# A change to a kernel

A Trainium2 kernel in Tile for eight cores. Each change is traced through the code before it is run; then its result is given, and at the end why.

## The inputs

From the reference program:

~~~python
kernel_name = 'mk_rec_standalone_d1_rec_cafcfc'
_drawn_inputs = setup_float32
def setup_float32(seed: int = 0):
    np.random.seed(seed)
    _w = jnp.asarray
    def _rec_inputs():
        import jax
        import jax.numpy as jnp
        _rk = jax.random.key(0)
        r_cin_inputs = 7.22013e-05 + 1.00017 * jax.random.normal(jax.random.fold_in(_rk, 1), (1024, 32, 64), jnp.float32)
        return r_cin_inputs
    r_cin_inputs = _rec_inputs()
    def _L0_rec_setup():
        import jax, jax.numpy as jnp
        import numpy as np
        FIELD = 32
        DIM = 64
        LAYER_SIZE = (128, 128)
        def _cin(x, weights, biases):
            B, F, D = x.shape
            hidden = x
            finals = []
            n_layers = len(weights)
            for i, (w, b) in enumerate(zip(weights, biases)):
                size = w.shape[0]
                z = jnp.einsum('bhd,bfd->bhfd', hidden, x).reshape(B, hidden.shape[1] * F, D)
                y = jnp.einsum('bcd,oc->bod', z, w) + b[None, :, None]
                y = jax.nn.relu(y)
                if i != n_layers - 1:
                    hidden, direct = (y[:, :size // 2, :], y[:, size // 2:, :])
                else:
                    direct = y
                finals.append(direct)
            return jnp.concatenate(finals, axis=1).sum(-1)
        key = jax.random.key(0)
        ks = jax.random.split(key, 5)
        B = 4096
        x = jax.random.normal(ks[0], (B, FIELD, DIM), dtype=jnp.float32)
        field_nums = [FIELD]
        params = {}
        for i, size in enumerate(LAYER_SIZE):
            in_ch = field_nums[-1] * field_nums[0]
            fan = 1.0 / np.sqrt(in_ch)
            params[f'w{i}'] = jax.random.uniform(ks[1 + 2 * i % 4], (size, in_ch), minval=-fan, maxval=fan, dtype=jnp.float32)
            params[f'b{i}'] = jax.random.uniform(ks[2 + 2 * i % 4], (size,), minval=-fan, maxval=fan, dtype=jnp.float32)
            field_nums.append(size // 2)
        return {'cin_inputs': x, 'w0': params['w0'], 'b0': params['b0'], 'w1': params['w1'], 'b1': params['b1']}
    _L0_rec_all = _L0_rec_setup()
    _L0_rec_in = {k: v for k, v in _L0_rec_all.items() if k in ('w0', 'b0', 'w1', 'b1', )}
    del _L0_rec_all
    return {
        "r_cin_inputs": r_cin_inputs,
        "L0_rec_w0": _L0_rec_in["w0"],
        "L0_rec_b0": _L0_rec_in["b0"],
        "L0_rec_w1": _L0_rec_in["w1"],
        "L0_rec_b1": _L0_rec_in["b1"],
    }
def setup_float32(seed=0):
    import zlib
    import numpy as np
    out = dict(_drawn_inputs(seed))
    spreads = {}
    factors = {}
    for name, (base, spread) in spreads.items():
        noise = np.random.default_rng([zlib.crc32(name.encode()), seed]).standard_normal(out[name].shape)
        drawn = base * np.exp(spread * noise) if base else spread * noise
        out[name] = jnp.asarray(drawn.astype(out[name].dtype))
    for name, factor in factors.items():
        out[name] = (out[name] * factor).astype(out[name].dtype)
    return out
def setup_inputs():
    return {k: jnp.asarray(v).astype(jnp.bfloat16) for k, v in setup_float32(0).items()}
~~~

## The kernel

This version passes the check below.

~~~python
import concourse.bass as bass
import concourse.tile as tile
from concourse import mybir
from concourse.masks import make_identity
ACT = mybir.ActivationFunctionType
ALU = mybir.AluOpType
ENG = mybir.EngineType
BF = mybir.dt.bfloat16
F32 = mybir.dt.float32
F = 32
D = 64
BLK = 512
HALF = 64
NR = [4, 4, 8, 16, 16, 8, 4, 4]
R0 = [sum(NR[:u]) for u in range(len(NR))]
NE = 56
def input_shard_spec():
    return {"r_cin_inputs": (("core_a", "core_b", "hbm"), None, None)}
def view(t, offset, dims):
    return bass.AP(t.tensor, t.offset + offset, dims)
def pitch(t):
    return t.ap[0][0]
def pieces(u):
    n = max(1, NR[u] // 8)
    return n, NR[u] * D // n
def kernel(tc, ins, outs):
    nc = tc.nc
    x = ins["r_cin_inputs"]
    w0, b0 = ins["L0_rec_w0"], ins["L0_rec_b0"]
    w1, b1 = ins["L0_rec_w1"], ins["L0_rec_b1"]
    out = outs[0]
    with (
        nc.allow_low_precision(reason="the sum over d stays fp32 in the engine; its one store is the bf16 output"),
        tc.sbuf_pool(name="const", bufs=1) as cst,
        tc.sbuf_pool(name="xa", bufs=2) as xa,
        tc.sbuf_pool(name="z", bufs=2) as zp,
        tc.sbuf_pool(name="h", bufs=2) as hp,
        tc.psum_pool(name="ps1", bufs=2) as ps1,
        tc.psum_pool(name="ps2", bufs=2) as ps2,
        tc.psum_pool(name="pst", bufs=2) as pst,
        tc.tile_pool(name="dram", bufs=1, space=bass.MemoryType.DRAM) as dram,
        tc.manual_schedule(engines={ENG.SP, ENG.PE, ENG.Activation, ENG.DVE, ENG.Pool}),
    ):
        scratch, loads, squares, prods, hiddens, hid, direct = {}, {}, {}, {}, {}, {}, {}
        def spread(u, engines):
            n = NR[u]
            xd = dram.tile([48, 2, n * D], BF, name="xd%d" % u)
            eng = iter(engines)
            for f0, fn in ((0, 32), (32, 16)):
                for h in range(2):
                    r0 = HALF * h + R0[u]
                    next(eng).dma_start(
                        out=xd[f0:f0 + fn, h, :].rearrange("f (b d) -> f b d", d=D),
                        in_=x[r0:r0 + n, 0:fn, :].rearrange("b f d -> f b d"))
            scratch[u] = xd
        def load(u, engines):
            W = NR[u] * D
            xd = scratch[u][:].rearrange("f h n -> f (h n)")
            row = pitch(xd)
            A = xa.tile([128, 2, W], BF, name="A%d" % u, tag="A", bufs=3)
            B = xa.tile([128, 4, 2, W], BF, name="B%d" % u, tag="B", bufs=3)
            eng = iter(engines)
            next(eng).dma_start(out=A[:].rearrange("p h n -> p (h n)"),
                                in_=view(xd, 0, [[row, F], [0, 4], [1, 2 * W]]))
            for k in range(4):
                next(eng).dma_start(out=B[:, k].rearrange("p h n -> p (h n)"),
                                    in_=view(xd, (4 * k + 1) * row, [[row, F], [row, 4], [1, 2 * W]]))
            n, w = pieces(u)
            XQ = xa.tile([128, BLK], BF, name="XQ")
            SQ = xa.tile([128, BLK], BF, name="SQ")
            next(eng).dma_start(out=XQ[0:64 * n, 0:w],
                                in_=view(xd, 0, [[w, 2 * n], [row, F], [1, w]]))
            loads[u] = A, B
            squares[u] = XQ, SQ
        def square(u):
            XQ, SQ = squares[u]
            n, w = pieces(u)
            nc.scalar.activation(SQ[0:64 * n, 0:w], XQ[0:64 * n, 0:w], ACT.Square)
        def products1(u, fine=False):
            A, B = loads[u]
            n, w = pieces(u)
            prods[u] = []
            for i in range(n):
                z = zp.tile([128, 4, 2, w], BF, name="z1", tag="z1", bufs=3)
                cols = slice(w * i, w * i + w)
                for k0, kn in ([(k, 1) for k in range(4)] if fine else [(0, 4)]):
                    nc.vector.tensor_tensor(
                        out=z[:, k0:k0 + kn],
                        in0=A[:, :, cols].unsqueeze(1).to_broadcast([128, kn, 2, w]),
                        in1=B[:, k0:k0 + kn, :, cols], op=ALU.mult)
                prods[u].append(z)
        def matmuls1(u):
            SQ = squares[u][1]
            n, w = pieces(u)
            psH = [ps1.tile([128, BLK], F32, name="psH") for i in range(n)]
            psD = [ps1.tile([128, BLK], F32, name="psD") for i in range(n)]
            for i in range(n):
                for k in range(4):
                    for half, pp in ((0, psH[i]), (1, psD[i])):
                        for h in range(2):
                            nc.tensor.matmul(
                                pp[64 * h:64 * h + 64, 0:w],
                                lhsT=w0T[:, k, 64 * half:64 * half + 64],
                                rhs=prods[u][i][:, k, h, :], start=(k == 0), stop=False,
                                tile_position=(0, 64 * h))
            for half, ps in ((0, psH), (1, psD)):
                for q in range(2 * n):
                    h, i = divmod(q, n)
                    nc.tensor.matmul(
                        ps[i][64 * h:64 * h + 64, 0:w],
                        lhsT=w0T[32 * q:32 * q + 32, 4, 64 * half:64 * half + 64],
                        rhs=SQ[32 * q:32 * q + 32, 0:w], start=False, stop=True,
                        tile_position=(32 * q, 64 * h))
            direct[u] = psD
            hiddens[u] = psH
        def relu1(u, i):
            n, w = pieces(u)
            Hs = hp.tile([128, w], BF, name="Hs", tag="Hs", bufs=3)
            nc.scalar.activation(Hs[:], hiddens[u][i][:, 0:w], ACT.Relu, bias=b0h[:])
            hid[u, i] = Hs
        def replicate(u, i, engines):
            n, w = pieces(u)
            hv = hid[u, i][:]
            ph = pitch(hv)
            H = hp.tile([128, 2, 4, w], BF, name="H", tag="H", bufs=4)
            eng = iter(engines)
            for h in range(2):
                for t, row, f0, fn in ((0, 0, 0, 32), (1, 32, 0, 32), (2, 16, 0, 32),
                                       (3, 48, 0, 16), (3, 0, 16, 16)):
                    next(eng).dma_start(
                        out=H[4 * f0:4 * (f0 + fn), h, t, :],
                        in_=view(hv, (64 * h + row) * ph, [[ph, fn], [0, 4], [1, w]]))
            hid[u, i] = H
        def sums(acc, rows, bias, r, col):
            junk = hp.tile([128, BLK], BF, name="junk", bufs=1)
            for j in range(rows):
                nc.scalar.activation(
                    junk[:, D * j:D * j + D], acc[:, D * j:D * j + D], ACT.Relu, bias=bias[:],
                    accum_out=r[:, col + j:col + j + 1])
        def column(u, i):
            n, w = pieces(u)
            c = R0[u] + (w // D) * i
            return (1, c - NE) if c >= NE else (0, c)
        def sums1(u, i):
            n, w = pieces(u)
            late, col = column(u, i)
            sums(direct[u][i], w // D, b0d, res1[late], col)
        def layer2(u, i, h, fine=False):
            A, B = loads[u]
            n, w = pieces(u)
            acc = ps2.tile([128, BLK], F32, name="acc")
            for t in (0, 2):
                z = zp.tile([128, 2, 4, w], BF, name="z2", tag="z2", bufs=5)
                for t0, tn in ((0, 1), (1, 1)) if fine else ((0, 2),):
                    nc.vector.tensor_tensor(
                        out=z[:, t0:t0 + tn],
                        in0=hid[u, i][:, h, t + t0:t + t0 + tn, :].unsqueeze(2).to_broadcast([128, tn, 4, w]),
                        in1=B[:, :, h, w * i:w * i + w].unsqueeze(1).to_broadcast([128, tn, 4, w]), op=ALU.mult)
                for tt in range(2):
                    for k in range(4):
                        c = 4 * (t + tt) + k
                        nc.tensor.matmul(acc[:, 0:w], lhsT=w1T[:, c, :], rhs=z[:, tt, k, :],
                                         start=(c == 0), stop=(c == 15))
            late, col = column(u, i)
            return lambda: sums(acc, w // D, b1t, res2[late][:, h], col)
        def transposed(r1, r2, rows, name):
            pt = pst.tile([rows, 3, 128], BF, name="pt")
            nc.tensor.transpose(pt[:, 0, :], r1[:], ident[:])
            for h in range(2):
                nc.tensor.transpose(pt[:, 1 + h, :], r2[:, h, :], ident[:])
            return pt
        def gather(pt, rows, r0, name, copy):
            mine = cst.tile([rows, 2, 192], BF, name="mine" + name)
            copy(mine[:, :, 0:64], pt[:, 0, :].rearrange("p (h o) -> p h o", h=2))
            copy(mine[:, :, 64:192], pt[:, 1:3, :])
            every = cst.tile([rows, 8, 2, 192], BF, name="every" + name)
            with tc.collective(replica_groups=[list(range(8))], shared_outs=[every[:]], sems=1) as cc:
                (recv,) = cc.sems
                cc.remote_dma_broadcast_einops(
                    every[:].rearrange("p r h o -> p r (h o)"), mine[:].rearrange("p h o -> p (h o)"),
                    remote_sem=recv, repeat="R p f -> S p R f")
                cc.wait_inc(recv, 16, acquire=[every[:]])
            nc.sync.dma_start(
                out=out.rearrange("(rh b) o -> b rh o", b=HALF)[r0:r0 + rows],
                in_=every[:].rearrange("p r h o -> p (r h) o"))
        def act_copy(o, i):
            nc.scalar.activation(o, i, ACT.Copy)
        S, P, C = nc.sync, nc.gpsimd, nc.scalar
        spread(0, (S, C, P, S))
        w0s = cst.tile([128, F, F], BF, name="w0s")
        C.dma_start(out=w0s[:].rearrange("o h f -> o (h f)"), in_=w0[:, :])
        w1s = cst.tile([128, 2 * F, F], BF, name="w1s")
        P.dma_start(out=w1s[:].rearrange("o h f -> o (h f)"), in_=w1[:, :])
        spread(1, (S, S, S, S))
        warm = cst.tile([128, 1], F32, name="warm")
        nc.vector.memset(warm[:], 0.0)
        act_copy(warm[:], warm[:])
        ident = cst.tile([128, 128], BF, name="ident")
        make_identity(nc, ident[:])
        load(0, (C, S, C, S, C, S))
        b0h = cst.tile([128, 1], BF, name="b0h")
        b0d = cst.tile([128, 1], BF, name="b0d")
        b1t = cst.tile([128, 1], BF, name="b1t")
        P.dma_start(out=b0h[0:64, :], in_=b0[0:64].unsqueeze(1))
        P.dma_start(out=b0h[64:128, :], in_=b0[0:64].unsqueeze(1))
        P.dma_start(out=b0d[0:64, :], in_=b0[64:128].unsqueeze(1))
        P.dma_start(out=b0d[64:128, :], in_=b0[64:128].unsqueeze(1))
        P.dma_start(out=b1t[:, :], in_=b1[:].unsqueeze(1))
        spread(2, (P,) * 4)
        load(1, (S,) * 6)
        w0e = zp.tile([128, F, 48], BF, name="w0e", tag="z2", bufs=5)
        w0f = w0s[:].rearrange("o h f -> o f h")
        nc.vector.tensor_add(out=w0e[:, :, 0:32], in0=w0s[:], in1=w0f)
        nc.vector.tensor_add(out=w0e[:, :, 32:48], in0=w0s[:, :, 0:16], in1=w0f[:, :, 0:16])
        we, p0 = w0e[:], pitch(w0e[:])
        twice = view(we, 16, [[p0, 128], [49, F]])
        nc.vector.tensor_scalar_mul(twice, twice, 0.5)
        w0g = cst.tile([128, 5, 128], BF, name="w0g")
        nc.vector.tensor_copy(w0g[:, 0:4].rearrange("o k (f q) -> o k f q", q=4),
                              view(we, 1, [[p0, 128], [4, 4], [49, F], [1, 4]]))
        nc.vector.tensor_copy(w0g[:, 4].rearrange("o (q f) -> o q f", q=4),
                              view(w0s[:], 0, [[pitch(w0s[:]), 128], [0, 4], [F + 1, F]]))
        w0T = cst.tile([128, 5, 128], BF, name="w0T")
        pt0 = pst.tile([128, 8, 128], BF, name="pt")
        for k in range(5):
            nc.tensor.transpose(pt0[:, k, :], w0g[:, k], ident[:])
        act_copy(w0T[:], pt0[:, 0:5, :])
        square(0)
        products1(0, fine=True)
        w1e = zp.tile([128, 2 * F, 48], BF, name="w1e", tag="z2", bufs=5)
        nc.vector.tensor_copy(w1e[:, :, 0:32], w1s[:])
        nc.vector.tensor_copy(w1e[:, :, 32:48], w1s[:, :, 0:16])
        p1 = pitch(w1e[:])
        w1g = zp.tile([128, 16, 128], BF, name="w1g", tag="z2", bufs=5)
        w1T = cst.tile([128, 16, 128], BF, name="w1T")
        for t, row, f0, fn in ((0, 0, 0, 32), (1, 32, 0, 32), (2, 16, 0, 32), (3, 48, 0, 16), (3, 0, 16, 16)):
            nc.vector.tensor_copy(
                w1g[:, 4 * t:4 * t + 4].rearrange("o k (f q) -> o k f q", q=4)[:, :, f0:f0 + fn],
                view(w1e[:], 48 * row + f0 + 1, [[p1, 128], [4, 4], [49, fn], [1, 4]]))
        res1 = [cst.tile([128, NE], BF, name="res1e"), cst.tile([128, HALF - NE], BF, name="res1l")]
        res2 = [cst.tile([128, 2, NE], BF, name="res2e"), cst.tile([128, 2, HALF - NE], BF, name="res2l")]
        matmuls1(0)
        relu1(0, 0)
        replicate(0, 0, (S, C, S, C, S, C, S, C, S, C))
        for t in range(2):
            pt = pst.tile([128, 8, 128], BF, name="pt")
            for k in range(8):
                nc.tensor.transpose(pt[:, k, :], w1g[:, 8 * t + k], ident[:])
            act_copy(w1T[:, 8 * t:8 * t + 8, :], pt[:])
        products1(1)
        square(1)
        matmuls1(1)
        relu1(1, 0)
        load(2, (S,) * 6)
        replicate(1, 0, (P,) * 10)
        spread(3, (P,) * 4)
        sums1(0, 0)
        products1(2)
        square(2)
        matmuls1(2)
        relu1(2, 0)
        load(3, (S,) * 6)
        replicate(2, 0, (S,) * 10)
        spread(4, (P,) * 4)
        sums1(1, 0)
        s = layer2(0, 0, 0, True); s()
        s = layer2(0, 0, 1); s()
        sums1(2, 0)
        s = layer2(1, 0, 0); s()
        s = layer2(1, 0, 1); s()
        square(3)
        s = layer2(2, 0, 0)
        products1(3)
        s()
        matmuls1(3)
        relu1(3, 0)
        relu1(3, 1)
        replicate(3, 0, (S, S, P, P, P, S, S, P, P, P))
        replicate(3, 1, (S, S, P, P, P, S, S, P, P, P))
        load(4, (S,) * 6)
        spread(5, (P,) * 4)
        s = layer2(2, 0, 1); s()
        sums1(3, 0)
        s = layer2(3, 0, 0); s()
        sums1(3, 1)
        s = layer2(3, 0, 1); s()
        square(4)
        s = layer2(3, 1, 0)
        products1(4)
        s()
        matmuls1(4)
        relu1(4, 0)
        relu1(4, 1)
        replicate(4, 0, (S, S, P, P, P, S, S, P, P, P))
        replicate(4, 1, (S, S, P, P, P, S, S, P, P, P))
        load(5, (S,) * 6)
        spread(6, (P,) * 4)
        spread(7, (P,) * 4)
        s = layer2(3, 1, 1); s()
        sums1(4, 0)
        s = layer2(4, 0, 0); s()
        sums1(4, 1)
        square(5)
        s = layer2(4, 0, 1)
        products1(5)
        s()
        matmuls1(5)
        relu1(5, 0)
        replicate(5, 0, (S, S, P, P, P, S, S, P, P, P))
        load(6, (S,) * 6)
        load(7, (S,) * 6)
        s = layer2(4, 1, 0); s()
        sums1(5, 0)
        square(6)
        s = layer2(4, 1, 1)
        products1(6)
        s()
        matmuls1(6)
        relu1(6, 0)
        replicate(6, 0, (S, S, P, P, P, S, S, P, P, P))
        square(7)
        s = layer2(5, 0, 0)
        products1(7)
        s()
        matmuls1(7)
        relu1(7, 0)
        replicate(7, 0, (S, S, P, P, P, S, S, P, P, P))
        s = layer2(5, 0, 1); s()
        sums1(6, 0)
        sums1(7, 0)
        s = layer2(6, 0, 0)
        pt = transposed(res1[0], res2[0], NE, "e")
        gather(pt, NE, 0, "e", act_copy)
        s()
        s = layer2(6, 0, 1); s()
        s = layer2(7, 0, 0); s()
        s = layer2(7, 0, 1); s()
        pt = transposed(res1[1], res2[1], HALF - NE, "l")
        gather(pt, HALF - NE, NE, "l", nc.vector.tensor_copy)
~~~

## The check

Each version is built for the chip and then run in the instruction-level simulator with its race detector on. The run must end, and the outputs must be finite and agree with the reference within bounds. A version can fail by a data race, a semaphore race, a deadlock, NaN or inf, wrong values, a read of memory that it has not written, or a refusal by the build. The simulator fills memory that was never written with NaN and refuses most reads of bytes that still belong to an earlier tile. Tile gives a tile its slot at its first write; tiles of one tag take their slots in the order in which the code first writes them, while other ready work may be reordered; a deadlock over slots is found when the kernel is built. The race detector takes semaphore waits and drains, with what follows from them, as order. Queue order serves between TensorE's matmuls and transposes, except in the row-tile case below; on another engine it does not order a compute instruction's write after an earlier compute instruction's read, whatever the distance. It also counts as data races, when nothing orders them, two engines on one PSUM bank and 32-partition quadrant, reads included; two matmuls from different row tiles of one tiling mode into one bank and quadrant; and two Pool instructions in which different Q7 cores both read or both write the same 16 partitions, the cores being counted from each operand's start partition. A wait on an engine's compute instruction covers its earlier compute instructions. Most reads of SBUF or PSUM bytes last written under another tensor's name are refused, padding included.

## Change 1, to the kernel above

~~~diff
--- before.py
+++ after.py
@@ -11,9 +11,9 @@
 D = 64
 BLK = 512
 HALF = 64
-NR = [4, 4, 8, 16, 16, 8, 4, 4]
+NR = [4, 8, 8, 16, 16, 8, 4]
 R0 = [sum(NR[:u]) for u in range(len(NR))]
-NE = 56
+NE = 52
 def input_shard_spec():
     return {"r_cin_inputs": (("core_a", "core_b", "hbm"), None, None)}
 def view(t, offset, dims):
@@ -115,21 +115,22 @@
             hiddens[u] = psH
         def relu1(u, i):
             n, w = pieces(u)
-            Hs = hp.tile([128, w], BF, name="Hs", tag="Hs", bufs=3)
-            nc.scalar.activation(Hs[:], hiddens[u][i][:, 0:w], ACT.Relu, bias=b0h[:])
+            Hs = hp.tile([64, 2, w], BF, name="Hs", tag="Hs", bufs=3)
+            for h in range(2):
+                p = slice(64 * h, 64 * h + 64)
+                nc.scalar.activation(Hs[:, h], hiddens[u][i][p, 0:w], ACT.Relu, bias=b0h[p])
             hid[u, i] = Hs
         def replicate(u, i, engines):
             n, w = pieces(u)
-            hv = hid[u, i][:]
+            hv = hid[u, i][:].rearrange("p h n -> p (h n)")
             ph = pitch(hv)
-            H = hp.tile([128, 2, 4, w], BF, name="H", tag="H", bufs=4)
+            H = hp.tile([128, 4, 2, w], BF, name="H", tag="H", bufs=4)
             eng = iter(engines)
-            for h in range(2):
-                for t, row, f0, fn in ((0, 0, 0, 32), (1, 32, 0, 32), (2, 16, 0, 32),
-                                       (3, 48, 0, 16), (3, 0, 16, 16)):
-                    next(eng).dma_start(
-                        out=H[4 * f0:4 * (f0 + fn), h, t, :],
-                        in_=view(hv, (64 * h + row) * ph, [[ph, fn], [0, 4], [1, w]]))
+            for t, row, f0, fn in ((0, 0, 0, 32), (1, 32, 0, 32), (2, 16, 0, 32),
+                                   (3, 48, 0, 16), (3, 0, 16, 16)):
+                next(eng).dma_start(
+                    out=H[4 * f0:4 * (f0 + fn), t].rearrange("p h n -> p (h n)"),
+                    in_=view(hv, row * ph, [[ph, fn], [0, 4], [1, 2 * w]]))
             hid[u, i] = H
         def sums(acc, rows, bias, r, col):
             junk = hp.tile([128, BLK], BF, name="junk", bufs=1)
@@ -154,7 +155,7 @@
                 for t0, tn in ((0, 1), (1, 1)) if fine else ((0, 2),):
                     nc.vector.tensor_tensor(
                         out=z[:, t0:t0 + tn],
-                        in0=hid[u, i][:, h, t + t0:t + t0 + tn, :].unsqueeze(2).to_broadcast([128, tn, 4, w]),
+                        in0=hid[u, i][:, t + t0:t + t0 + tn, h, :].unsqueeze(2).to_broadcast([128, tn, 4, w]),
                         in1=B[:, :, h, w * i:w * i + w].unsqueeze(1).to_broadcast([128, tn, 4, w]), op=ALU.mult)
                 for tt in range(2):
                     for k in range(4):
@@ -186,18 +187,19 @@
         def act_copy(o, i):
             nc.scalar.activation(o, i, ACT.Copy)
         S, P, C = nc.sync, nc.gpsimd, nc.scalar
-        spread(0, (S, C, P, S))
+        spread(0, (S, C, P, P))
         w0s = cst.tile([128, F, F], BF, name="w0s")
-        C.dma_start(out=w0s[:].rearrange("o h f -> o (h f)"), in_=w0[:, :])
+        S.dma_start(out=w0s[:].rearrange("o h f -> o (h f)"), in_=w0[:, :])
         w1s = cst.tile([128, 2 * F, F], BF, name="w1s")
         P.dma_start(out=w1s[:].rearrange("o h f -> o (h f)"), in_=w1[:, :])
-        spread(1, (S, S, S, S))
+        ident = cst.tile([128, 128], BF, name="ident")
+        make_identity(nc, ident[:])
+        spread(1, (P, P, P, P))
         warm = cst.tile([128, 1], F32, name="warm")
         nc.vector.memset(warm[:], 0.0)
         act_copy(warm[:], warm[:])
-        ident = cst.tile([128, 128], BF, name="ident")
-        make_identity(nc, ident[:])
-        load(0, (C, S, C, S, C, S))
+        load(0, (S, S, S, P, P, S))
+        load(1, (S,) * 6)
         b0h = cst.tile([128, 1], BF, name="b0h")
         b0d = cst.tile([128, 1], BF, name="b0d")
         b1t = cst.tile([128, 1], BF, name="b1t")
@@ -207,7 +209,6 @@
         P.dma_start(out=b0d[64:128, :], in_=b0[64:128].unsqueeze(1))
         P.dma_start(out=b1t[:, :], in_=b1[:].unsqueeze(1))
         spread(2, (P,) * 4)
-        load(1, (S,) * 6)
         w0e = zp.tile([128, F, 48], BF, name="w0e", tag="z2", bufs=5)
         w0f = w0s[:].rearrange("o h f -> o f h")
         nc.vector.tensor_add(out=w0e[:, :, 0:32], in0=w0s[:], in1=w0f)
@@ -239,101 +240,70 @@
                 view(w1e[:], 48 * row + f0 + 1, [[p1, 128], [4, 4], [49, fn], [1, 4]]))
         res1 = [cst.tile([128, NE], BF, name="res1e"), cst.tile([128, HALF - NE], BF, name="res1l")]
         res2 = [cst.tile([128, 2, NE], BF, name="res2e"), cst.tile([128, 2, HALF - NE], BF, name="res2l")]
+        def block(u, i, h, *between, fine=False):
+            finish = layer2(u, i, h, fine)
+            for f, *args in between:
+                f(*args)
+            finish()
+        def layer1(u, *replicas):
+            matmuls1(u)
+            for i, engines in enumerate(replicas):
+                relu1(u, i)
+                replicate(u, i, engines)
         matmuls1(0)
         relu1(0, 0)
-        replicate(0, 0, (S, C, S, C, S, C, S, C, S, C))
+        replicate(0, 0, (S, P, S, P, S))
         for t in range(2):
             pt = pst.tile([128, 8, 128], BF, name="pt")
             for k in range(8):
                 nc.tensor.transpose(pt[:, k, :], w1g[:, 8 * t + k], ident[:])
             act_copy(w1T[:, 8 * t:8 * t + 8, :], pt[:])
+        square(1)
         products1(1)
-        square(1)
-        matmuls1(1)
-        relu1(1, 0)
         load(2, (S,) * 6)
-        replicate(1, 0, (P,) * 10)
-        spread(3, (P,) * 4)
+        layer1(1, (P,) * 5)
+        spread(3, (S,) * 4)
+        load(3, (S,) * 6)
         sums1(0, 0)
-        products1(2)
-        square(2)
-        matmuls1(2)
-        relu1(2, 0)
-        load(3, (S,) * 6)
-        replicate(2, 0, (S,) * 10)
-        spread(4, (P,) * 4)
+        block(0, 0, 0, fine=True)
+        block(0, 0, 1, (square, 2), (products1, 2))
+        layer1(2, (P,) * 5)
+        spread(4, (S,) * 4)
+        load(4, (S,) * 6)
         sums1(1, 0)
-        s = layer2(0, 0, 0, True); s()
-        s = layer2(0, 0, 1); s()
+        block(1, 0, 0)
+        block(1, 0, 1, (square, 3), (products1, 3))
+        layer1(3, (P,) * 5, (P,) * 5)
+        spread(5, (S,) * 4)
+        load(5, (S,) * 6)
+        spread(6, (S,) * 4)
+        load(6, (S,) * 6)
         sums1(2, 0)
-        s = layer2(1, 0, 0); s()
-        s = layer2(1, 0, 1); s()
-        square(3)
-        s = layer2(2, 0, 0)
-        products1(3)
-        s()
-        matmuls1(3)
-        relu1(3, 0)
-        relu1(3, 1)
-        replicate(3, 0, (S, S, P, P, P, S, S, P, P, P))
-        replicate(3, 1, (S, S, P, P, P, S, S, P, P, P))
-        load(4, (S,) * 6)
-        spread(5, (P,) * 4)
-        s = layer2(2, 0, 1); s()
+        block(2, 0, 0)
         sums1(3, 0)
-        s = layer2(3, 0, 0); s()
+        block(2, 0, 1)
         sums1(3, 1)
-        s = layer2(3, 0, 1); s()
-        square(4)
-        s = layer2(3, 1, 0)
-        products1(4)
-        s()
-        matmuls1(4)
-        relu1(4, 0)
-        relu1(4, 1)
-        replicate(4, 0, (S, S, P, P, P, S, S, P, P, P))
-        replicate(4, 1, (S, S, P, P, P, S, S, P, P, P))
-        load(5, (S,) * 6)
-        spread(6, (P,) * 4)
-        spread(7, (P,) * 4)
-        s = layer2(3, 1, 1); s()
+        block(3, 0, 0, (square, 4), (products1, 4))
+        layer1(4, (P,) * 5, (P,) * 5)
+        block(3, 0, 1)
         sums1(4, 0)
-        s = layer2(4, 0, 0); s()
+        block(3, 1, 0)
         sums1(4, 1)
-        square(5)
-        s = layer2(4, 0, 1)
-        products1(5)
-        s()
-        matmuls1(5)
-        relu1(5, 0)
-        replicate(5, 0, (S, S, P, P, P, S, S, P, P, P))
-        load(6, (S,) * 6)
-        load(7, (S,) * 6)
-        s = layer2(4, 1, 0); s()
+        block(3, 1, 1)
+        block(4, 0, 0, (square, 5), (products1, 5))
+        layer1(5, (P,) * 5)
+        block(4, 0, 1)
         sums1(5, 0)
-        square(6)
-        s = layer2(4, 1, 1)
-        products1(6)
-        s()
-        matmuls1(6)
-        relu1(6, 0)
-        replicate(6, 0, (S, S, P, P, P, S, S, P, P, P))
-        square(7)
-        s = layer2(5, 0, 0)
-        products1(7)
-        s()
-        matmuls1(7)
-        relu1(7, 0)
-        replicate(7, 0, (S, S, P, P, P, S, S, P, P, P))
-        s = layer2(5, 0, 1); s()
+        block(4, 1, 0, (square, 6), (products1, 6))
+        layer1(6, (P,) * 5)
+        block(4, 1, 1)
         sums1(6, 0)
-        sums1(7, 0)
-        s = layer2(6, 0, 0)
+        block(5, 0, 0)
+        finish = layer2(5, 0, 1)
         pt = transposed(res1[0], res2[0], NE, "e")
         gather(pt, NE, 0, "e", act_copy)
-        s()
-        s = layer2(6, 0, 1); s()
-        s = layer2(7, 0, 0); s()
-        s = layer2(7, 0, 1); s()
+        finish()
+        block(6, 0, 0)
+        block(6, 0, 1)
         pt = transposed(res1[1], res2[1], HALF - NE, "l")
         gather(pt, HALF - NE, NE, "l", nc.vector.tensor_copy)
~~~

### Trace

1. The diff, hunk by hunk.
 - `NR` becomes `[4, 8, 8, 16, 16, 8, 4]` and `NE` 52: units, `R0`, result columns, gather row counts.
 - `relu1`: `Hs` becomes `[64, 2, w]`, written by two activations, the second reading PSUM partitions 64-127.
 - `replicate`: `H` becomes `[128, 4, 2, w]`, filled by five DMAs instead of ten.
 - `layer2`: `in0` index order.
 - Start-up: DMA queues, `make_identity` placement, `load(1)` earlier.
 - `block` and `layer1` helpers, and a new order of `square`, `products1`, `matmuls1`, `sums1`, `layer2`, loads and spreads; tags A, B, XQ, SQ, z1, z2, Hs, H, psH, psD, acc, pt.

2. Counts. `NR` sums to 4+8+8+16+16+8+4 = 64, and `R0` = 0, 4, 12, 20, 36, 52, 60. `column` sends c >= 52 to the late buffers: units 5 (52..59 → 0..7) and 6 (60..63 → 8..11), 12 columns = `HALF - NE`. Units 0-4 fill 0..51. The early `transposed` follows `sums1(4, 1)` and `block(4, 1, 1)`, so every early column is written by then. The count closes.

3. `relu1` and `replicate`. For h=1 the input and `b0h[p]` start at partition 64 and the output at 0; both halves of `b0h` hold `b0[0:64]`. The activation reads fp32 PSUM and writes bf16 SBUF, which ScalarE may do. For w=512 `hv` is 64 rows of 1024 elements; (2, 16, 0, 32) reads rows 16..47, (3, 48, 0, 16) rows 48..63, (3, 0, 16, 16) rows 0..15, so no read passes row 63. Each run of `2 * w` elements fills both halves of `H[.., t]`, and `layer2` reads `[:, t, h, :]` of it. Five engines in the tuple suit five DMAs. `Hs` grows from 1 KiB to 2 KiB in three slots, 3 KiB in all: small growth. The layout agrees on both sides.

4. Loads: can the S queue block something it later feeds? A and B have three slots. `load(3)` needs unit 0's B, last read by `block(0, 0, 1)`; that block needs `H` of unit 0, whose DMAs on S and P come earlier, and `products1(2)`, fed by `load(2)` earlier on S. `load(4)` waits for `block(1, 0, 1)`, whose `products1(3)` uses `load(3)`, earlier on S. `load(5)` waits for `block(2, 0, 1)`. `load(6)` waits for `block(3, 1, 1)`, with `products1(4)` fed by `load(4)`. XQ has two slots: `load(5)` needs `square(3)`, written before it, and `load(6)` needs `square(4)`, which does not depend on `load(6)`. No cycle from the loads alone.

5. `H` has four slots: 0, 1, 2, (3,0), then (3,1) takes unit 0's, free after `block(0, 0, 1)`; (4,0) and (4,1) take those of units 1 and 2, whose blocks stand before `layer1(4)`; 5 and 6 take those of (3,0) and (3,1), used up by then. `Hs` rotates over three and is freed by DMAs on S and P issued earlier. These close.

6. PSUM. `ps1` has two slots for `psH` and two for `psD`, `ps2` two for `acc`, `pst` two for `pt`: eight banks, all of PSUM, so no bank is spare. `psH` is freed by `relu1`, `psD` by `sums1`. Is every `sums1` placed before the matmuls that need its slot?
 - `matmuls1(0)`: psD slot 0. `matmuls1(1)`: slot 1.
 - `matmuls1(2)`: slot 0 after `sums1(0, 0)`, which is written before it.
 - `matmuls1(3)`: `pieces(3)` gives n = 2, w = 512, so two `psD` tiles. At that point `sums1(1, 0)` has been written, so unit 1's slot is free. Unit 2's `psD` is still unread: `sums1(2, 0)` is written only after `layer1(3, ...)` and the loads. One slot is free and two are needed.

7. Does the queue order let `sums1(2, 0)` get ahead? The pool of engines under `tc.manual_schedule(engines={... ENG.PE, ENG.Activation ...})` names both engines, which indicates they run in the written order. On Activation the order is `square(3)`, the sums of `block(1, 0, 1)`, `relu1(3, 0)`, `relu1(3, 1)`, `sums1(2, 0)`. On PE, `matmuls1(3)` runs i=0 into psH[0] and psD[0], then i=1 into psH[1] and psD[1]. The first write of psD[1] needs unit 2's slot. Only afterwards come the square matmuls with `stop=True` into psH[0].
 `relu1(3, 0)` reads psH[0] and must wait for that last matmul. So PE's i=1 matmul waits for `sums1(2, 0)`; that waits behind `relu1(3, 0)` on Activation; that waits for PE matmuls queued behind the blocked one. The three form a cycle.

8. Does a line break it? The earlier version wrote `sums1(2, 0)` before `matmuls1(3)`, well ahead of its `relu1(3, ...)`; the change moved it below `layer1(3, ...)`. Only `sums1` reads `direct[2][0]`, so nothing else can free the bank. Calling the slots in either rotation changes nothing: two live tiles are wanted beside a third one still held. The cycle stands unless the written order on PE or on Activation is not kept.

9. Remaining places. `matmuls1(4)` stands after `sums1(3, 0)` and `sums1(3, 1)`, so both slots are free. `matmuls1(5)` stands after `sums1(4, 0)`, and `matmuls1(6)` after `sums1(4, 1)`, so these do not repeat the fault. `acc` has two slots; each `block` calls its `finish` after the squares and products, and the early gather holds one `acc` while using `pt` only. Start-up: `ident` is built before its transposes, and `w0s` is loaded on S before the adds read it; the tracked dependencies order both.

10. Weighing. The row split, the half-partition `Hs` and the new `H` layout are consistent. The decisive fault is the third `psD` tile at unit 3: two banks for `psD`, unit 2's still unread, and its reader queued on Activation behind a ReLU that needs matmuls behind the blocked one. It is met on any schedule that keeps the written order, and a slot cycle is found when the kernel is built. The forecast is a deadlock.

Verdict before the run: it deadlocks (chance of passing: 7 in 100).

### Result

The version deadlocked.

~~~text
concourse.bass_interp.DeadlockException: Deadlock detected!
Tile psD_504 (needed by I-523, InstMatmult from kernel.py::101) is waiting for a slot of tag 'psD' (without tag= or offset=, a tile's tag is its name) of pool 'ps1' (bufs=2); all of that tag's slots are held by psD_382, psD_503.
Tile B6_584 (needed by I-586, InstDMACopy from kernel.py::66) is waiting for a slot of tag 'B' of pool 'xa' (bufs=3); all of that tag's slots are held by B3_310, B4_418, B5_569.
If the tiles on a line above must be live at the same time, raise bufs= for their tag or give some of them another tag.
Core 0, ins I-524, InstMatmult from kernel.py::101 deadlocked waiting for instruction I-523, InstMatmult from kernel.py::101 to start in instruction I-524
Core 0, ins I-525, InstMatmult from kernel.py::101 deadlocked waiting for instruction I-524, InstMatmult from kernel.py::101 to start in instruction I-525
Core 0, ins I-529, InstMatmult from kernel.py::101 deadlocked waiting for instruction I-526, InstMatmult from kernels/tile_own_6
~~~

## Trying a fix

Steps 6 and 7 found it. In the message `psD_504` is unit 3's second accumulator, and `psD_503` and unit 2's `psD_382` hold both slots. The `B6_584` line follows from the stall. `sums1(2, 0)` can again precede `layer1(3, ...)`; for a third `psD` slot no bank is spare.

~~~diff
--- before.py
+++ after.py
@@ -274,4 +274,5 @@
         block(1, 0, 0)
         block(1, 0, 1, (square, 3), (products1, 3))
+        sums1(2, 0)
         layer1(3, (P,) * 5, (P,) * 5)
         spread(5, (S,) * 4)
@@ -279,5 +280,4 @@
         spread(6, (S,) * 4)
         load(6, (S,) * 6)
-        sums1(2, 0)
         block(2, 0, 0)
         sums1(3, 0)
~~~

Activation now reads unit 2's `psD` before `relu1(3, 0)`, and its matmuls stand earlier on PE, so both `psD` slots come free for unit 3. Later units already have their sums first. `load(6)` then waits only for `block(3, 1, 1)`, whose inputs precede it. No tile grows. The remaining risk is what the deadlock hid: the 52- and 12-row gathers, the activations that shift partitions, and the merged replica rows. The counts for these close. Chance of passing: 88 in 100.

The patched version passed the check.

The run confirms that this one call stalled the build and that the 52- and 12-row gathers, shifted activations and merged rows hold in the check, which runs in the simulator. It cures the fault. "waits only for `block(3, 1, 1)`" is false: `load(6)` also waits on `spread(6)`, and its XQ on `square(4)`. No other place needs mending.

## Why change 1 failed

Tiles of one tag take their slots in written order, and `ps1` has `bufs=2` for `psD`. Before a `matmuls1` whose `pieces(u)` gives n = 2, both slots must therefore be released by readers that are not queued behind that step's own ReLUs. Before the change, `sums1(2, 0)` stood above `matmuls1(3)` and `relu1(3, 0)`, and this placement kept the cycle from forming.

On a chip. The build stops while the instructions are being ordered, so no program exists and nothing reaches a chip.

The trace in hindsight. Steps 6 and 7 decided it, and they hold. Step 7 inferred from `tc.manual_schedule` that each engine keeps its written order. The message shows it for the tensor queue, and the deadlock fits it on Activation, where `sums1(2, 0)` had its inputs and would have freed the slot if it could have passed `relu1(3, 0)`. Step 4 found no cycle from the loads alone, and the patched version bears that out, since its loads are unchanged. The trace named no second fault, and the run showed none.

To carry over. When a reordering moves the last reader of a tile past a step that takes tiles of the same tag, count the free slots there. If they are too few, check whether the reader is queued behind an instruction that needs work queued behind the write that lacks a slot.
